# Four-layer graph network forward pass over 128 graphs of 64 nodes

A Trainium2 kernel in Tile, and a series of changes to it. Each change is traced through the code, then its result is given.

The kernel handles 128 graphs in eight groups of sixteen, with two graphs stacked on the 128 partitions and eight pairs along the free dimension. `layer0` computes a filtered convolution over all edges of one group, and `layers123` runs a hyperbolic attention layer, a normalised convolution and a message layer on its output `x1`. Both are Python generators, and `interleave` alternates their steps so that `layer0` of group g + 1 is emitted between steps of `layers123` of group g. TensorE writes `pbig` (three slots of two banks) and `psm` (two slots of one bank), ScalarE and VectorE read them, GpSimd works on SBUF tiles, and DMAs move data through `sq_d` in DRAM. Semaphores come from the tracked reads and writes of each tile, and a tag's slot passes on when the earlier tile's last access is done.

## The inputs

The reference program's inputs, by name, type and shape:

~~~text
x: float32 [128, 64, 128]
adj: float32 [128, 64, 64]
L0_gnn_W1: float32 [128, 64]
L0_gnn_b1: float32 [128]
L0_gnn_W2: float32 [128, 128]
L0_gnn_b2: float32 [128]
L0_gnn_Wa: float32 [128, 128]
L0_gnn_Wd1: float32 [128, 128]
L0_gnn_bd1: float32 [128]
L0_gnn_Wd2: float32 [128, 128]
L0_gnn_bd2: float32 [128]
L1_gnn_W: float32 [128, 128]
L1_gnn_b_lin: float32 [128]
L1_gnn_att_w1: float32 [128, 256]
L1_gnn_att_b1: float32 [128]
L1_gnn_att_w2: float32 [1, 128]
L1_gnn_att_b2: float32 [1]
L1_gnn_mlp_w1: float32 [128, 256]
L1_gnn_mlp_b1: float32 [128]
L1_gnn_mlp_w2: float32 [128, 128]
L1_gnn_mlp_b2: float32 [128]
L2_gnn_W: float32 [128, 128]
L2_gnn_b: float32 [128]
L3_gnn_W_msg: float32 [256, 128]
L3_gnn_W_upd: float32 [256, 128]
~~~

## The kernel

This version passes the check below.

~~~python
import math
from contextlib import ExitStack
import numpy as np
import concourse.bass as bass
import concourse.tile as tile
from concourse import mybir
from concourse.masks import make_identity
from concourse._compat import with_exitstack
F32 = mybir.dt.float32
U32 = mybir.dt.uint32
I32 = mybir.dt.int32
AF = mybir.ActivationFunctionType
ALU = mybir.AluOpType
AX = mybir.AxisListType
B, N, D = 128, 64, 128
NG = 64
NP = 8
GROUPS = B // (2 * NP)
P = 128
LN2 = float(np.log(2.0))
WIDTH = np.float32(5.0) / np.float32(NG - 1)
COEFF = float(np.float32(-0.5) / (WIDTH * WIDTH))
EPS_LN = 1e-5
MIN_NORM2 = 1e-30
MAXNORM = 1.0 - 0.004
ATMAX = float(np.float32(1.0 - 1e-07))
OM_MIN = float(np.float32(1.0 - ATMAX * ATMAX))
EXP_MAX = float(2.0**60)
def interleave(*gens):
    gens = list(gens)
    while gens:
        gens = [g for g in gens if next(g, gens) is not gens]
@with_exitstack
def gnn_stack_kernel(ctx: ExitStack, tc: tile.TileContext, ins, out: bass.AP):
    nc = tc.nc
    PSUM = bass.MemoryType.PSUM
    const = ctx.enter_context(tc.tile_pool(name="const", bufs=1))
    pers = ctx.enter_context(tc.tile_pool(name="pers", bufs=2))
    l0 = ctx.enter_context(tc.tile_pool(name="l0", bufs=2))
    wide = ctx.enter_context(tc.tile_pool(name="wide", bufs=1))
    edge = ctx.enter_context(tc.tile_pool(name="edge", bufs=1))
    tiny = ctx.enter_context(tc.tile_pool(name="tiny", bufs=2))
    pbig = ctx.enter_context(tc.tile_pool(name="pbig", bufs=3, space=PSUM))
    psm = ctx.enter_context(tc.tile_pool(name="psm", bufs=2, space=PSUM))
    dram = ctx.enter_context(tc.tile_pool(name="dram", bufs=1, space=bass.MemoryType.DRAM))
    V, S, G, T = nc.vector, nc.scalar, nc.gpsimd, nc.tensor
    def bl(ap, n):
        return ap.unsqueeze(len(ap.shape)).to_broadcast([*ap.shape, n])
    def bm(ap, n):
        return ap.unsqueeze(1).to_broadcast([ap.shape[0], n, ap.shape[1]])
    ident = const.tile([P, P], F32, name="ident")
    make_identity(nc, ident)
    ident2 = const.tile([P, N], F32, name="ident2")
    V.tensor_tensor(ident2, ident[:, 0:N], ident[:, N:P], ALU.add)
    ones = const.tile([P, P], F32, name="ones")
    G.memset(ones, 1.0)
    nln2 = const.tile([P, P], F32, name="nln2")
    G.memset(nln2, -LN2)
    gi = const.tile([P, 1], I32, name="gi")
    G.iota(gi[0:NG, :], [[0, 1]], base=0, channel_multiplier=1)
    G.iota(gi[NG:P, :], [[0, 1]], base=0, channel_multiplier=1)
    noff = const.tile([P, 1], F32, name="noff")
    V.tensor_copy(noff, gi)
    V.tensor_scalar(noff, noff, -float(WIDTH), None, ALU.mult)
    def column(name):
        t = const.tile([P, 1], F32, name="c_" + name)
        nc.sync.dma_start(out=t, in_=ins[name].rearrange("(d o) -> d o", o=1))
        return t
    def row(name, dst=None):
        if dst is None:
            dst = const.tile([P, P], F32, name="r_" + name)
        nc.sync.dma_start(out=dst, in_=ins[name].partition_broadcast(P))
        return dst
    def transposed(src, dst, rows=P):
        ps = psm.tile([P, 512], F32, name="sm", tag="sm")
        T.transpose(ps[:rows, :P], src, ident)
        V.tensor_copy(dst, ps[:rows, :P])
    def weight_t(ap, name, dst=None):
        raw = wide.tile([P, P], F32, name="raw", tag="raw", bufs=2)
        nc.sync.dma_start(out=raw, in_=ap)
        if dst is None:
            dst = const.tile([P, P], F32, name=name)
        transposed(raw, dst)
        return dst, raw
    w1raw = wide.tile([P, P], F32, name="raw", tag="raw", bufs=2)
    nc.sync.dma_start(out=w1raw[:, 0:NG], in_=ins["L0_gnn_W1"])
    nc.sync.dma_start(out=w1raw[:, NG:P], in_=ins["L0_gnn_W1"])
    w1T = const.tile([P, P], F32, name="w1T")
    transposed(w1raw, w1T)
    b1 = column("L0_gnn_b1")
    waT, _ = weight_t(ins["L0_gnn_Wa"], "waT")
    wd1T, _ = weight_t(ins["L0_gnn_Wd1"], "wd1T")
    bd1 = column("L0_gnn_bd1")
    wd2T, _ = weight_t(ins["L0_gnn_Wd2"], "wd2T")
    w2T, w2raw = weight_t(ins["L0_gnn_W2"], "w2T")
    b2s = column("L0_gnn_b2")
    w2sum = const.tile([P, 1], F32, name="w2sum")
    V.tensor_reduce(w2sum, w2raw, AX.X, ALU.add)
    V.scalar_tensor_tensor(b2s, w2sum, -LN2, b2s, ALU.mult, ALU.add)
    bd2s = row("L0_gnn_bd2")
    ps = psm.tile([P, 512], F32, name="sm", tag="sm")
    T.matmul(ps[:, :P], lhsT=nln2, rhs=wd2T, start=True, stop=True)
    V.tensor_tensor(bd2s, ps[:, :P], bd2s, ALU.add)
    wlinT, _ = weight_t(ins["L1_gnn_W"], "wlinT")
    attT = const.tile([P, 2 * P], F32, name="attT")
    weight_t(ins["L1_gnn_att_w1"][:, P:2 * P], None, attT[:, 0:P])
    weight_t(ins["L1_gnn_att_w1"][:, 0:P], None, attT[:, P:2 * P])
    ab1 = column("L1_gnn_att_b1")
    ab2 = const.tile([P, 1], F32, name="ab2")
    nc.sync.dma_start(out=ab2, in_=ins["L1_gnn_att_b2"].partition_broadcast(P))
    zw2 = const.tile([P, 63], F32, name="zw2")
    G.memset(zw2, 0.0)
    nc.sync.dma_start(out=zw2[:, 31:32], in_=ins["L1_gnn_att_w2"].rearrange("o d -> d o"))
    m1aT, _ = weight_t(ins["L1_gnn_mlp_w1"][:, 0:P], "m1aT")
    m1bT, _ = weight_t(ins["L1_gnn_mlp_w1"][:, P:2 * P], "m1bT")
    mb1 = column("L1_gnn_mlp_b1")
    m2T, _ = weight_t(ins["L1_gnn_mlp_w2"], "m2T")
    mb2 = row("L1_gnn_mlp_b2")
    hb = row("L1_gnn_b_lin")
    hb2 = const.tile([P, P], F32, name="hb2")
    hbn = const.tile([P, 4], F32, name="hbn")
    V.tensor_tensor(hb2, hb, hb, ALU.mult)
    V.tensor_reduce(hbn[:, 0:1], hb2, AX.X, ALU.add)
    V.tensor_scalar(hbn[:, 0:1], hbn[:, 0:1], MIN_NORM2, None, ALU.max)
    S.activation(hbn[:, 0:1], hbn[:, 0:1], AF.Sqrt)
    S.activation(hbn[:, 1:2], hbn[:, 0:1], AF.Tanh)
    V.tensor_scalar(hbn[:, 1:2], hbn[:, 1:2], MAXNORM, None, ALU.min)
    V.reciprocal(hbn[:, 2:3], hbn[:, 0:1])
    V.tensor_tensor(hbn[:, 1:2], hbn[:, 1:2], hbn[:, 2:3], ALU.mult)
    V.tensor_scalar(hb, hb, hbn[:, 1:2], None, ALU.mult)
    V.tensor_tensor(hb2, hb, hb, ALU.mult)
    hby2 = const.tile([P, 1], F32, name="hby2")
    V.tensor_reduce(hby2, hb2, AX.X, ALU.add)
    w2g = const.tile([P, P], F32, name="w2g")
    nc.sync.dma_start(out=w2g, in_=ins["L2_gnn_W"])
    b2g = row("L2_gnn_b")
    wmsg = const.tile([P, 2 * P], F32, name="wmsg")
    nc.sync.dma_start(out=wmsg.rearrange("d (s u) -> d s u", s=2),
                      in_=ins["L3_gnn_W_msg"].rearrange("(s d) u -> d s u", s=2))
    wupd = const.tile([P, 2, P], F32, name="wupd")
    nc.sync.dma_start(out=wupd, in_=ins["L3_gnn_W_upd"].rearrange("(s d) u -> d s u", s=2))
    adjbds, tqbds = [], []
    for k in range(2):
        adjbds.append(const.tile([P, NP, P], F32, name=f"adjbd{k}"))
        G.memset(adjbds[k], 0.0)
    tqbds.append(const.tile([P, NP, P], F32, name="tqbd"))
    G.memset(tqbds[0], 0.0)
    x_d, adj_d = ins["x"], ins["adj"]
    sq_d = dram.tile([B, N * N], F32, name="sq_d")
    state = {"ev": 0}
    def evac(dst, src):
        state["ev"] ^= 1
        if state["ev"]:
            S.copy(dst, src)
        else:
            V.tensor_copy(dst, src)
    def wtile(name, bufs=None):
        return wide.tile([P, NP, D], F32, name=name, tag=name, **({"bufs": bufs} if bufs else {}))
    def etile(name):
        return edge.tile([P, NP, N], F32, name=name, tag=name)
    def ttile(name, *shape):
        return tiny.tile([P, *(shape or (NP,))], F32, name=name, tag=name)
    def transposes(dst, src):
        for h in range(NP // 4):
            pt = psm.tile([P, 4, P], F32, name="sm", tag="sm")
            for k in range(4):
                T.transpose(pt[:, k, :], src[:, 4 * h + k, :], ident)
            evac(dst[:, 4 * h:4 * h + 4, :], pt)
    def nodes_mm(lhsT, rhs, done):
        for h in range(NP // 4):
            pt = psm.tile([P, 4, P], F32, name="sm", tag="sm")
            for k in range(4):
                p = 4 * h + k
                T.matmul(pt[:, k, :], lhsT=lhsT(p), rhs=rhs(p), start=True, stop=True)
            done(h, pt)
    def half(t, h):
        return t[:, 4 * h:4 * h + 4]
    def reduce_d(dst, src):
        V.tensor_reduce(dst, src, AX.X, ALU.add)
    def layernorm(x, xm, rstd, tmp):
        m = ttile("ln_m")
        reduce_d(m, x)
        V.tensor_scalar(m, m, 1.0 / D, None, ALU.mult)
        V.tensor_tensor(xm, x, bl(m, D), ALU.subtract)
        S.activation(tmp, xm, AF.Square)
        v = ttile("ln_v")
        reduce_d(v, tmp)
        V.tensor_scalar(v, v, 1.0 / D, EPS_LN, ALU.mult, ALU.add)
        S.activation(v, v, AF.Sqrt)
        V.reciprocal(rstd, v)
    def relu_scaled(dst, xm, r):
        V.scalar_tensor_tensor(dst, xm, 0.0, bl(r, D), ALU.max, ALU.mult)
    def series(r, s, z, mask, poly):
        V.tensor_scalar(poly, z, 1.0 / 11, 1.0 / 9, ALU.mult, ALU.add)
        for c in (1.0 / 7, 1.0 / 5, 1.0 / 3, 1.0):
            V.tensor_tensor(poly, poly, z, ALU.mult)
            V.tensor_scalar(poly, poly, c, None, ALU.add)
        V.tensor_scalar(mask, z, 0.01, None, ALU.is_lt)
        V.copy_predicated(r, mask.bitcast(U32), poly)
    def artanh_ratio(r, s):
        lp, lm = ttile("at_p"), ttile("at_m")
        S.activation(lp, s, AF.Ln, bias=1.0, scale=1.0)
        S.activation(lm, s, AF.Ln, bias=1.0, scale=-1.0)
        z, rs, mask = ttile("at_z"), ttile("at_r"), ttile("at_k")
        V.tensor_tensor(lp, lp, lm, ALU.subtract)
        V.reciprocal(rs, s)
        V.scalar_tensor_tensor(r, lp, 0.5, rs, ALU.mult, ALU.mult)
        V.tensor_tensor(z, s, s, ALU.mult)
        series(r, s, z, mask, lm)
    def norm_of(n, n2):
        V.tensor_scalar(n, n2, MIN_NORM2, None, ALU.max)
        S.activation(n, n, AF.Sqrt)
    def exp_ln_set():
        tc.keep_in_program_order(S.preload_act_table_set("natural_log_exp_and_others"))
    def softplus(dst, pre, bias, e, l):
        S.activation(e, pre, AF.Exp, bias=bias)
        V.tensor_scalar(e, e, EXP_MAX, None, ALU.min)
        S.activation(l, e, AF.Ln, bias=1.0)
        V.scalar_tensor_tensor(dst, pre, bias, l, ALU.add, ALU.max)
    def load(g):
        x = pers.tile([P, NP, D], F32, name="x", tag="x")
        adj = pers.tile([P, NP, N], F32, name="adj", tag="adj", bufs=3)
        gs = slice(2 * NP * g, 2 * NP * (g + 1))
        nc.sync.dma_start(out=adj, in_=adj_d[gs].rearrange("(p b) i j -> (b i) p j", b=2))
        nc.sync.dma_start(out=x, in_=x_d[gs].rearrange("(p b) i d -> (b i) p d", b=2))
        asq = wide.tile([P, NP, N], F32, name="asq", tag="asq")
        G.tensor_tensor(asq, adj, adj, ALU.mult)
        nc.sync.dma_start(
            out=sq_d[gs].rearrange("(p b) (i j) -> (b i) p j", b=2, i=N), in_=asq)
        return {"x": x, "adj": adj}
    def layer0(g, st):
        x = st["x"]
        xm, tmp, rstd = wtile("a0"), wtile("a1"), ttile("rstd0")
        layernorm(x, xm, rstd, tmp)
        relu_scaled(tmp, xm, rstd)
        hT = wtile("a2")
        transposes(hT, tmp)
        rfT = wtile("a0")
        for h in range(2):
            pt = psm.tile([P, 4, P], F32, name="sm", tag="sm")
            T.matmul(pt.rearrange("f k n -> f (k n)"), lhsT=waT,
                     rhs=half(hT, h).rearrange("d k n -> d (k n)"), start=True, stop=True)
            evac(half(rfT, h), pt)
        yT = wtile("a1")
        exp_ln_set()
        yield
        for b in range(2 * NP):
            bb = 2 * NP * g + b
            e = l0.tile([P, 2048], F32, name="e", tag="e")
            flat = adj_d[bb].rearrange("(h i) j -> h (i j)", h=2)
            for h in range(2):
                nc.sync.dma_start(out=e[NG * h:NG * h + NG, :], in_=flat[h].partition_broadcast(NG))
            sqv = sq_d[bb].rearrange("(h k c) -> h k c", h=2, k=4)
            S.activation(e, e, AF.Square, bias=noff)
            S.activation(e, e, AF.Exp, scale=COEFF)
            rfb = rfT[:, b // 2, N * (b % 2):N * (b % 2) + N]
            yb = yT[:, b // 2, N * (b % 2):N * (b % 2) + N].rearrange("f (h k i) -> f k h i", h=2, k=4)
            for k in range(4):
                ra = l0.tile([P, 2, 512], F32, name="ra", tag="ra", bufs=3)
                nc.sync.dma_start(out=ra, in_=sqv[:, k, :].partition_broadcast(P))
                rav = ra.rearrange("f h (i j) -> f (h i) j", j=N)
                G.tensor_tensor(rav, rav, bm(rfb, 16), ALU.mult)
                pre = pbig.tile([P, 2, 512], F32, name="big", tag="big")
                for h in range(2):
                    T.matmul(pre[:, h, :], lhsT=w1T[NG * h:NG * h + NG, :],
                             rhs=e[NG * h:NG * h + NG, 512 * k:512 * k + 512], start=True, stop=True)
                ex = l0.tile([P, 2, 512], F32, name="ex", tag="ex")
                sp = l0.tile([P, 2, 512], F32, name="sp", tag="sp")
                softplus(sp, pre, b1, ex, ex)
                wf = pbig.tile([P, 2, 512], F32, name="big", tag="big")
                for h in range(2):
                    T.matmul(wf[:, h, :], lhsT=w2T, rhs=sp[:, h, :], start=True, stop=True)
                V.scalar_tensor_tensor(sp, wf, b2s, ra, ALU.add, ALU.mult)
                V.tensor_reduce(yb[:, k], sp.rearrange("f h (i j) -> f h i j", i=8), AX.X, ALU.add)
                yield
        pre = pbig.tile([P, 2, 512], F32, name="big", tag="big")
        for h in range(2):
            T.matmul(pre[:, h, :], lhsT=wd1T, rhs=half(yT, h).rearrange("f k n -> f (k n)"),
                     start=True, stop=True)
        ex = l0.tile([P, 2, 512], F32, name="ex", tag="ex")
        sp = l0.tile([P, 2, 512], F32, name="sp", tag="sp")
        softplus(sp, pre, bd1, ex, ex)
        spn = sp.rearrange("d h (k n) -> d (h k) n", k=4)
        xb = wtile("a2")
        G.tensor_tensor(xb, x, bm(bd2s, NP), ALU.add)
        x1 = pers.tile([P, NP, D], F32, name="x1", tag="x1")
        nodes_mm(lambda p: spn[:, p, :], lambda p: wd2T,
                 lambda h, pt: V.tensor_tensor(half(x1, h), pt, half(xb, h), ALU.add))
        st["x1"] = x1
        yield
    def layers123(g, st):
        x1, adj, adjbd = st["x1"], st["adj"], adjbds[g % 2]
        gs = slice(2 * NP * g, 2 * NP * (g + 1))
        halves = adj_d[gs].rearrange("(p b) i j -> b i p j", b=2)
        for b in range(2):
            nc.sync.dma_start(out=adjbd[N * b:N * b + N, :, N * b:N * b + N], in_=halves[b])
        xm, tmp, rstd = wtile("b0"), wtile("b1"), ttile("rstd1")
        layernorm(x1, xm, rstd, tmp)
        h1 = wtile("b2")
        relu_scaled(h1, xm, rstd)
        hT = wtile("b3")
        transposes(hT, h1)
        yield
        mx = wtile("b0")
        nodes_mm(lambda p: hT[:, p, :], lambda p: wlinT, lambda h, pt: evac(half(mx, h), pt))
        n2 = ttile("n2", 2, NP)
        mhb = ttile("mhb")
        S.activation(tmp, h1, AF.Square)
        reduce_d(n2[:, 0], tmp)
        S.activation(h1, mx, AF.Square)
        reduce_d(n2[:, 1], h1)
        G.tensor_tensor(tmp, mx, bm(hb, NP), ALU.mult)
        reduce_d(mhb, tmp)
        nn = ttile("nn", 2, NP)
        norm_of(nn, n2)
        xn, mxn = nn[:, 0], nn[:, 1]
        s, r = ttile("s"), ttile("r")
        V.tensor_scalar(s, xn, ATMAX, None, ALU.min)
        artanh_ratio(r, s)
        rr = ttile("rr", 2, NP)
        V.reciprocal(rr, nn)
        arg = ttile("arg")
        V.tensor_tensor(arg, r, s, ALU.mult)
        V.tensor_tensor(arg, arg, rr[:, 0], ALU.mult)
        V.tensor_tensor(arg, arg, mxn, ALU.mult)
        t = ttile("t")
        S.activation(t, arg, AF.Tanh)
        yield
        V.tensor_scalar(t, t, MAXNORM, None, ALU.min)
        V.tensor_tensor(t, t, rr[:, 1], ALU.mult)
        xx, xy, den, ca, cc = (ttile(n) for n in ("xx", "xy", "den", "ca", "cc"))
        def mobius(xx, xy, y2):
            V.tensor_scalar(ca, xy, 2.0, 1.0, ALU.mult, ALU.add)
            if isinstance(y2, tuple):
                V.tensor_scalar(den, xx, y2[0], None, ALU.mult)
                V.tensor_tensor(den, den, ca, ALU.add)
                V.tensor_scalar(ca, ca, y2[0], None, ALU.add)
            else:
                V.tensor_tensor(den, xx, y2, ALU.mult)
                V.tensor_tensor(den, den, ca, ALU.add)
                V.tensor_tensor(ca, ca, y2, ALU.add)
            V.tensor_scalar(den, den, 1e-15, None, ALU.max)
            V.reciprocal(den, den)
            V.tensor_tensor(ca, ca, den, ALU.mult)
            V.tensor_scalar(cc, xx, -1.0, 1.0, ALU.mult, ALU.add)
            V.tensor_tensor(cc, cc, den, ALU.mult)
        V.tensor_tensor(xy, mhb, t, ALU.mult)
        V.tensor_tensor(xx, n2[:, 1], t, ALU.mult)
        V.tensor_tensor(xx, xx, t, ALU.mult)
        mobius(xx, xy, (hby2,))
        V.tensor_tensor(ca, ca, t, ALU.mult)
        V.tensor_tensor(mx, mx, bl(ca, D), ALU.mult)
        G.tensor_tensor(tmp, bm(hb, NP), bl(cc, D), ALU.mult)
        V.tensor_tensor(mx, mx, tmp, ALU.add)
        hn2, hn, sc = ttile("hn2"), ttile("hn"), ttile("sc")
        def proj_scale(v, tmp):
            S.activation(tmp, v, AF.Square)
            reduce_d(hn2, tmp)
            norm_of(hn, hn2)
            V.reciprocal(sc, hn)
            V.tensor_scalar(sc, sc, MAXNORM, 1.0, ALU.mult, ALU.min)
        proj_scale(mx, tmp)
        hh = wtile("hh")
        V.tensor_tensor(hh, mx, bl(sc, D), ALU.mult)
        h2, beta = ttile("h2"), ttile("beta")
        S.activation(tmp, hh, AF.Square)
        reduce_d(h2, tmp)
        V.tensor_scalar(beta, h2, -1.0, 1.0, ALU.mult, ALU.add)
        transposes(hT, hh)
        hsq = h1
        S.activation(hsq, hT, AF.Square)
        yield
        U, Sx = wtile("U"), wtile("Sx")
        for q in range(NP // 2):
            pt = psm.tile([P, 2, 2 * P], F32, name="sm", tag="sm")
            for k in range(2):
                T.matmul(pt[:, k, :], lhsT=hT[:, 2 * q + k, :], rhs=attT, start=True, stop=True)
            evac(U[:, 2 * q:2 * q + 2, :], pt[:, :, 0:P])
            evac(Sx[:, 2 * q:2 * q + 2, :], pt[:, :, P:2 * P])
        gram, R = etile("gram"), etile("R")
        def blocks(dst, h, pt):
            for b in range(2):
                evac(half(dst, h)[N * b:N * b + N], pt[N * b:N * b + N, :, N * b:N * b + N])
        nodes_mm(lambda p: hT[:, p, :], lambda p: hT[:, p, :], lambda h, pt: blocks(gram, h, pt))
        for h in range(2):
            pt = psm.tile([P, 4, P], F32, name="sm", tag="sm")
            T.matmul(pt.rearrange("f k n -> f (k n)"), lhsT=ones,
                     rhs=half(hsq, h).rearrange("d k n -> d (k n)"), start=True, stop=True)
            blocks(R, h, pt)
        yield
        h2b, betab = bl(h2, N), bl(beta, N)
        e1, e2, e3, e4 = etile("e1"), etile("e2"), etile("e3"), etile("e4")
        bR = etile("bR")
        V.scalar_tensor_tensor(e1, gram, -2.0, R, ALU.mult, ALU.add)
        G.tensor_tensor(e2, R, h2b, ALU.mult)
        V.scalar_tensor_tensor(e2, gram, -2.0, e2, ALU.mult, ALU.add)
        V.tensor_scalar(e2, e2, 1.0, 1e-15, ALU.add, ALU.max)
        V.reciprocal(e2, e2)
        G.tensor_tensor(e3, e1, h2b, ALU.add)
        V.scalar_tensor_tensor(e3, e3, 0.0, e2, ALU.max, ALU.mult)
        V.tensor_scalar(bR, R, -1.0, 1.0, ALU.mult, ALU.add)
        G.tensor_tensor(e4, bR, betab, ALU.mult)
        V.tensor_tensor(e4, e4, e2, ALU.mult)
        V.tensor_scalar(e4, e4, OM_MIN, None, ALU.max)
        rt, lp, mask = etile("rt"), etile("lp"), etile("mask")
        V.tensor_scalar(rt, e3, MIN_NORM2, None, ALU.max)
        S.activation(rt, rt, AF.Sqrt)
        V.tensor_scalar(rt, rt, ATMAX, None, ALU.min)
        S.activation(lp, rt, AF.Ln, bias=1.0)
        S.activation(e4, e4, AF.Ln)
        yield
        V.scalar_tensor_tensor(lp, e4, -0.5, lp, ALU.mult, ALU.add)
        V.reciprocal(rt, rt)
        V.tensor_tensor(rt, lp, rt, ALU.mult)
        series(rt, None, e3, mask, lp)
        V.tensor_tensor(rt, rt, e2, ALU.mult)
        qT, qn, pn, pq = etile("qT"), etile("qn"), etile("pn"), etile("pq")
        V.tensor_tensor(qT, rt, bR, ALU.mult)
        V.tensor_tensor(qT, qT, bR, ALU.mult)
        V.tensor_tensor(qn, rt, betab, ALU.mult)
        V.scalar_tensor_tensor(pn, e1, 1.0, qn, ALU.add, ALU.mult)
        V.tensor_scalar(pn, pn, -1.0, None, ALU.mult)
        V.tensor_tensor(qn, qn, betab, ALU.mult)
        idb = bm(ident2, NP)
        G.tensor_tensor(pq, qn, idb, ALU.mult)
        V.tensor_tensor(pq, pq, pn, ALU.add)
        G.tensor_tensor(e4, pq, idb, ALU.mult)
        cs = ttile("cs")
        reduce_d(cs, e4)
        xself = wtile("xself")
        V.tensor_tensor(xself, hh, bl(cs, D), ALU.mult)
        V.tensor_tensor(Sx, Sx, bl(cs, D), ALU.mult)
        yield
        att = etile("att")
        for p in range(NP):
            pa = psm.tile([P, 512], F32, name="sm", tag="sm")
            for io in range(8):
                if io % 4 == 0:
                    lt = edge.tile([P, 32, N], F32, name="lt", tag="lt", bufs=2)
                    here = slice(8 * io, 8 * io + 32)
                    G.tensor_tensor(lt, bm(ident2, 32), bl(qT[:, p, here], N), ALU.mult)
                    V.copy_predicated(lt, bl(ident2[:, here].bitcast(U32), N), bm(pq[:, p, :], 32))
                pre = pbig.tile([P, 2, 512], F32, name="big", tag="big")
                for what in range(2):
                    for b in range(2):
                        rows = slice(N * b, N * b + N)
                        if what == 0:
                            T.matmul(pre[:, b, :], lhsT=U[rows, p, :], rhs=lt[rows, 8 * (io % 4):8 * (io % 4) + 8, :],
                                     start=True, stop=False)
                        else:
                            T.matmul(pre[:, b, :], lhsT=Sx[rows, p, :],
                                     rhs=bl(ident2[rows, 8 * io:8 * io + 8], N), start=False, stop=True)
                a = edge.tile([P, 2, 512], F32, name="a", tag="a", bufs=2)
                S.activation(a, pre, AF.Silu, bias=ab1)
                for b in range(2):
                    c = 8 * b + io
                    q, rr_ = c // 4, c % 4
                    T.matmul(pa[32 * q:32 * q + 32, :], lhsT=zw2[:, 31 - rr_:63 - rr_], rhs=a[:, b, :],
                             start=(rr_ == 0), stop=(rr_ == 3))
                yield
            asb = edge.tile([P, 512], F32, name="asb", tag="asb", bufs=2)
            V.tensor_copy(asb, pa)
            for q in range(4):
                nc.sync.dma_start(
                    out=att[32 * q:32 * q + 32, p, :],
                    in_=asb[32 * q:32 * q + 4, :].rearrange("r (i j) -> r i j", j=N))
        S.activation(att, att, AF.Sigmoid, bias=ab2)
        V.tensor_tensor(att, att, adj, ALU.mult)
        G.tensor_tensor(e1, att, pn, ALU.mult)
        tp = ttile("tp")
        reduce_d(tp, e1)
        V.tensor_tensor(qn, att, qn, ALU.mult)
        G.tensor_tensor(e1, idb, bl(tp, N), ALU.mult)
        tqbd = tqbds[0]
        for b in range(2):
            rows = slice(N * b, N * b + N)
            V.tensor_tensor(tqbd[rows, :, rows], qn[rows], e1[rows], ALU.add)
        tqT, supT = wtile("b0"), wtile("b1")
        transposes(tqT, tqbd)
        nodes_mm(lambda p: hh[:, p, :], lambda p: tqT[:, p, :], lambda h, pt: evac(half(supT, h), pt))
        xsT = wtile("b0")
        transposes(xsT, xself)
        hid = wtile("b2")
        for h in range(2):
            pt = psm.tile([P, 4, P], F32, name="sm", tag="sm")
            fl = pt.rearrange("f k n -> f (k n)")
            T.matmul(fl, lhsT=m1aT, rhs=half(xsT, h).rearrange("d k n -> d (k n)"), start=True, stop=False)
            T.matmul(fl, lhsT=m1bT, rhs=half(supT, h).rearrange("d k n -> d (k n)"), start=False, stop=True)
            S.activation(half(hid, h), pt, AF.Silu, bias=mb1)
        yield
        G.tensor_tensor(xself, xself, bm(mb2, NP), ALU.add)
        u = wtile("b0")
        nodes_mm(lambda p: hid[:, p, :], lambda p: m2T,
                 lambda h, pt: V.tensor_tensor(half(u, h), pt, half(xself, h), ALU.add))
        un2, un, uh, k_ = ttile("un2"), ttile("un"), ttile("uh"), ttile("k_")
        tmp = wtile("b1")
        S.activation(tmp, u, AF.Square)
        reduce_d(un2, tmp)
        tmp2 = wtile("b2")
        G.tensor_tensor(tmp2, u, hh, ALU.mult)
        reduce_d(uh, tmp2)
        norm_of(un, un2)
        rb = ttile("rb")
        V.tensor_scalar(rb, beta, 1e-15, None, ALU.max)
        V.reciprocal(rb, rb)
        V.tensor_tensor(rb, rb, un, ALU.mult)
        S.activation(k_, rb, AF.Tanh)
        yield
        V.reciprocal(un, un)
        V.tensor_tensor(k_, k_, un, ALU.mult)
        V.tensor_tensor(xy, uh, k_, ALU.mult)
        V.tensor_tensor(un2, un2, k_, ALU.mult)
        V.tensor_tensor(un2, un2, k_, ALU.mult)
        mobius(h2, xy, un2)
        V.tensor_tensor(cc, cc, k_, ALU.mult)
        V.tensor_tensor(u, u, bl(cc, D), ALU.mult)
        G.tensor_tensor(tmp, hh, bl(ca, D), ALU.mult)
        V.tensor_tensor(u, u, tmp, ALU.add)
        proj_scale(u, tmp)
        pn_ = ttile("pn_")
        V.tensor_tensor(pn_, hn, sc, ALU.mult)
        V.tensor_scalar(s, pn_, ATMAX, 1e-15, ALU.min, ALU.max)
        artanh_ratio(r, s)
        V.tensor_tensor(r, r, sc, ALU.mult)
        V.tensor_tensor(u, u, bl(r, D), ALU.mult)
        S.activation(u, u, AF.Silu)
        yield
        S.activation(tmp, u, AF.Square)
        reduce_d(un2, tmp)
        norm_of(un, un2)
        S.activation(k_, un, AF.Tanh)
        V.tensor_scalar(k_, k_, MAXNORM, None, ALU.min)
        V.reciprocal(un, un)
        V.tensor_tensor(k_, k_, un, ALU.mult)
        x2 = wtile("U")
        V.tensor_tensor(u, u, bl(k_, D), ALU.mult)
        V.tensor_tensor(x2, u, x1, ALU.add)
        yield
        xm, tmp, rstd = wtile("b0"), wtile("b1"), ttile("rstd2")
        layernorm(x2, xm, rstd, tmp)
        dn = ttile("dn")
        reduce_d(dn, adj)
        V.tensor_scalar(dn, dn, 1e-8, None, ALU.add)
        S.activation(dn, dn, AF.Sqrt)
        V.reciprocal(dn, dn)
        V.tensor_tensor(rstd, rstd, dn, ALU.mult)
        hs = wtile("b2")
        relu_scaled(hs, xm, rstd)
        adjT = wtile("b3")
        transposes(adjT, adjbd)
        deg = ttile("deg")
        reduce_d(deg, adjT)
        sT = wtile("b0")
        nodes_mm(lambda p: hs[:, p, :], lambda p: adjT[:, p, :], lambda h, pt: evac(half(sT, h), pt))
        G.tensor_tensor(x2, x2, bm(b2g, NP), ALU.add)
        x3 = wtile("Sx")
        nodes_mm(lambda p: sT[:, p, :], lambda p: w2g,
                 lambda h, pt: V.tensor_tensor(half(x3, h), pt, bl(half(dn, h), D), ALU.mult))
        V.tensor_tensor(x3, x3, x2, ALU.add)
        yield
        xm, tmp, rstd = wtile("b0"), wtile("b1"), ttile("rstd3")
        layernorm(x3, xm, rstd, tmp)
        h3 = wtile("b2")
        relu_scaled(h3, xm, rstd)
        h3T = wtile("b3")
        transposes(h3T, h3)
        ind, rdeg = ttile("ind"), ttile("rdeg")
        V.tensor_scalar(ind, deg, 0.0, None, ALU.is_gt)
        V.tensor_scalar(rdeg, deg, 1.0, None, ALU.max)
        V.reciprocal(rdeg, rdeg)
        V.tensor_tensor(rdeg, rdeg, ind, ALU.mult)
        xs, xr = wtile("b0"), wtile("b1")
        for q in range(NP // 2):
            pt = psm.tile([P, 2, 2 * P], F32, name="sm", tag="sm")
            for k in range(2):
                T.matmul(pt[:, k, :], lhsT=h3T[:, 2 * q + k, :], rhs=wmsg, start=True, stop=True)
            two = slice(2 * q, 2 * q + 2)
            S.copy(xs[:, two, :], pt[:, :, 0:P])
            V.tensor_tensor(xr[:, two, :], pt[:, :, P:2 * P], bl(ind[:, two], D), ALU.mult)
        msg = wtile("b2")
        nodes_mm(lambda p: adjbd[:, p, :], lambda p: xs[:, p, :],
                 lambda h, pt: V.tensor_tensor(half(msg, h), pt, bl(half(rdeg, h), D), ALU.mult))
        V.tensor_tensor(msg, msg, xr, ALU.add)
        msgT = wtile("b0")
        transposes(msgT, msg)
        y = wtile("b1")
        for h in range(2):
            pt = psm.tile([P, 4, P], F32, name="sm", tag="sm")
            for k in range(4):
                p = 4 * h + k
                T.matmul(pt[:, k, :], lhsT=h3T[:, p, :], rhs=wupd[:, 0, :], start=True, stop=False)
                T.matmul(pt[:, k, :], lhsT=msgT[:, p, :], rhs=wupd[:, 1, :], start=False, stop=True)
            V.tensor_tensor(half(y, h), pt, half(x3, h), ALU.add)
        gs = slice(2 * NP * g, 2 * NP * (g + 1))
        nc.sync.dma_start(out=out[gs].rearrange("(p b) i d -> (b i) p d", b=2), in_=y)
        yield
    sts = [load(0)]
    interleave(layer0(0, sts[0]))
    sts.append(load(1))
    for g in range(GROUPS):
        if g + 2 < GROUPS:
            sts.append(load(g + 2))
        gens = [layers123(g, sts[g])]
        if g + 1 < GROUPS:
            gens.append(layer0(g + 1, sts[g + 1]))
        interleave(*gens)
_INS = ["x", "adj", "L0_gnn_W1", "L0_gnn_b1", "L0_gnn_W2", "L0_gnn_b2", "L0_gnn_Wa", "L0_gnn_Wd1",
        "L0_gnn_bd1", "L0_gnn_Wd2", "L0_gnn_bd2", "L1_gnn_W", "L1_gnn_b_lin", "L1_gnn_att_w1",
        "L1_gnn_att_b1", "L1_gnn_att_w2", "L1_gnn_att_b2", "L1_gnn_mlp_w1", "L1_gnn_mlp_b1",
        "L1_gnn_mlp_w2", "L1_gnn_mlp_b2", "L2_gnn_W", "L2_gnn_b", "L3_gnn_W_msg", "L3_gnn_W_upd"]
def kernel(**inputs):
    import concourse.bacc as _bacc
    from concourse.bass_utils import run_bass_kernel_spmd as _run
    nc = _bacc.Bacc("TRN2", target_bir_lowering=False, num_devices=1)
    arrays, args = {}, {}
    for name in _INS:
        a = np.ascontiguousarray(inputs[name])
        arrays[f"in_{name}_dram"] = a
        args[name] = nc.dram_tensor(
            f"in_{name}_dram", a.shape, mybir.dt.from_np(a.dtype), kind="ExternalInput").ap()
    out = nc.dram_tensor("out_0_dram", (B, N, D), F32, kind="ExternalOutput").ap()
    with tile.TileContext(nc) as tc:
        gnn_stack_kernel(tc, args, out)
    r = _run(nc, [arrays], core_ids=[0])
    return r.results[0]["out_0_dram"]
~~~

## The check

Each version is built for the chip and then run in the instruction-level simulator with its race detector on. The run must end, and the outputs must be finite and agree with the reference within bounds. A version can fail by a data race (a PSUM bank conflict among them), a semaphore race, a deadlock, NaN or inf, wrong values, a read of memory that it has not written, or a refusal by the build. The simulator fills memory that was never written with NaN and refuses most reads of bytes that still belong to an earlier tile. Tile gives a tile its slot at its first write; tiles of one tag take their slots in the order in which the code first writes them, while other ready work may be reordered; a deadlock over slots is found when the kernel is built.

## Change 1, to the kernel above

~~~diff
--- before.py
+++ after.py
@@ -26,10 +26,19 @@
 ATMAX = float(np.float32(1.0 - 1e-07))
 OM_MIN = float(np.float32(1.0 - ATMAX * ATMAX))
 EXP_MAX = float(2.0**60)
-def interleave(*gens):
-    gens = list(gens)
-    while gens:
-        gens = [g for g in gens if next(g, gens) is not gens]
+def interleave(a, b, na, nb):
+    done = 0
+    for i in range(na):
+        if next(a, "end") == "end":
+            break
+        want = (i + 1) * nb // na
+        while done < want:
+            next(b, None)
+            done += 1
+    for _ in a:
+        pass
+    for _ in b:
+        pass
 @with_exitstack
 def gnn_stack_kernel(ctx: ExitStack, tc: tile.TileContext, ins, out: bass.AP):
     nc = tc.nc
@@ -214,22 +223,24 @@
         tc.keep_in_program_order(S.preload_act_table_set("natural_log_exp_and_others"))
     def softplus(dst, pre, bias, e, l):
         S.activation(e, pre, AF.Exp, bias=bias)
-        V.tensor_scalar(e, e, EXP_MAX, None, ALU.min)
+        G.tensor_scalar(e, e, EXP_MAX, 0.0, ALU.min, ALU.max)
         S.activation(l, e, AF.Ln, bias=1.0)
         V.scalar_tensor_tensor(dst, pre, bias, l, ALU.add, ALU.max)
-    def load(g):
+    def layer0(g, st):
         x = pers.tile([P, NP, D], F32, name="x", tag="x")
-        adj = pers.tile([P, NP, N], F32, name="adj", tag="adj", bufs=3)
+        adj = pers.tile([P, NP, N], F32, name="adj", tag="adj")
+        adjbd = adjbds[g % 2]
         gs = slice(2 * NP * g, 2 * NP * (g + 1))
         nc.sync.dma_start(out=adj, in_=adj_d[gs].rearrange("(p b) i j -> (b i) p j", b=2))
         nc.sync.dma_start(out=x, in_=x_d[gs].rearrange("(p b) i d -> (b i) p d", b=2))
+        halves = adj_d[gs].rearrange("(p b) i j -> b i p j", b=2)
+        for b in range(2):
+            nc.sync.dma_start(out=adjbd[N * b:N * b + N, :, N * b:N * b + N], in_=halves[b])
         asq = wide.tile([P, NP, N], F32, name="asq", tag="asq")
         G.tensor_tensor(asq, adj, adj, ALU.mult)
         nc.sync.dma_start(
             out=sq_d[gs].rearrange("(p b) (i j) -> (b i) p j", b=2, i=N), in_=asq)
-        return {"x": x, "adj": adj}
-    def layer0(g, st):
-        x = st["x"]
+        yield
         xm, tmp, rstd = wtile("a0"), wtile("a1"), ttile("rstd0")
         layernorm(x, xm, rstd, tmp)
         relu_scaled(tmp, xm, rstd)
@@ -286,14 +297,10 @@
         x1 = pers.tile([P, NP, D], F32, name="x1", tag="x1")
         nodes_mm(lambda p: spn[:, p, :], lambda p: wd2T,
                  lambda h, pt: V.tensor_tensor(half(x1, h), pt, half(xb, h), ALU.add))
-        st["x1"] = x1
+        st.update(x1=x1, adj=adj, adjbd=adjbd)
         yield
     def layers123(g, st):
-        x1, adj, adjbd = st["x1"], st["adj"], adjbds[g % 2]
-        gs = slice(2 * NP * g, 2 * NP * (g + 1))
-        halves = adj_d[gs].rearrange("(p b) i j -> b i p j", b=2)
-        for b in range(2):
-            nc.sync.dma_start(out=adjbd[N * b:N * b + N, :, N * b:N * b + N], in_=halves[b])
+        x1, adj, adjbd = st["x1"], st["adj"], st["adjbd"]
         xm, tmp, rstd = wtile("b0"), wtile("b1"), ttile("rstd1")
         layernorm(x1, xm, rstd, tmp)
         h1 = wtile("b2")
@@ -457,13 +464,13 @@
                     q, rr_ = c // 4, c % 4
                     T.matmul(pa[32 * q:32 * q + 32, :], lhsT=zw2[:, 31 - rr_:63 - rr_], rhs=a[:, b, :],
                              start=(rr_ == 0), stop=(rr_ == 3))
-                yield
             asb = edge.tile([P, 512], F32, name="asb", tag="asb", bufs=2)
             V.tensor_copy(asb, pa)
             for q in range(4):
                 nc.sync.dma_start(
                     out=att[32 * q:32 * q + 32, p, :],
                     in_=asb[32 * q:32 * q + 4, :].rearrange("r (i j) -> r i j", j=N))
+            yield
         S.activation(att, att, AF.Sigmoid, bias=ab2)
         V.tensor_tensor(att, att, adj, ALU.mult)
         G.tensor_tensor(e1, att, pn, ALU.mult)
@@ -594,16 +601,12 @@
         gs = slice(2 * NP * g, 2 * NP * (g + 1))
         nc.sync.dma_start(out=out[gs].rearrange("(p b) i d -> (b i) p d", b=2), in_=y)
         yield
-    sts = [load(0)]
-    interleave(layer0(0, sts[0]))
-    sts.append(load(1))
     for g in range(GROUPS):
-        if g + 2 < GROUPS:
-            sts.append(load(g + 2))
-        gens = [layers123(g, sts[g])]
-        if g + 1 < GROUPS:
-            gens.append(layer0(g + 1, sts[g + 1]))
-        interleave(*gens)
+        st = {}
+        for _ in layer0(g, st):
+            pass
+        for _ in layers123(g, st):
+            pass
 _INS = ["x", "adj", "L0_gnn_W1", "L0_gnn_b1", "L0_gnn_W2", "L0_gnn_b2", "L0_gnn_Wa", "L0_gnn_Wd1",
         "L0_gnn_bd1", "L0_gnn_Wd2", "L0_gnn_bd2", "L1_gnn_W", "L1_gnn_b_lin", "L1_gnn_att_w1",
         "L1_gnn_att_b1", "L1_gnn_att_w2", "L1_gnn_att_b2", "L1_gnn_mlp_w1", "L1_gnn_mlp_b1",
~~~

The change runs layer0 and layers123 of each group one after the other, moves the loads and the adjbd writes into layer0, gives adj two buffers, rewrites interleave, and moves the softplus clamp to GpSimd with a second max against 0.0. Two things are to be checked: whether every operand of the G.tensor_scalar clamp lies in SBUF, and whether each adjbds[g % 2] rewrite follows the last read by its earlier group.

`softplus` receives `ex` for both `e` and `l`. That tile comes from the `l0` pool, which names no space and so lies in SBUF. The line `G.tensor_scalar(e, e, EXP_MAX, 0.0, ALU.min, ALU.max)` reads and writes this tile alone. The PSUM tile `pre` is read by `S.activation` and `V.scalar_tensor_tensor`. The Trainium skill's page on PSUM bars GpSimd from that memory, and no clamp operand lies there. An exponential is never negative, so the max against 0.0 changes no value.

Each of the two `adjbds` tiles is cleared once by `G.memset`. Group g writes its two diagonal blocks in `layer0` and reads the tile last in the `msg` products through `adjbd[:, p, :]`. The loop emits `layer0` and `layers123` of a group whole before the next group. The rewrite by group g + 2 therefore stands after that read, and the tracked dependency makes its DMA wait. The off-diagonal blocks stay zero. `st.update(x1=x1, adj=adj, adjbd=adjbd)` runs before `layers123` begins, so every lookup finds its tile.

Verdict: it passes the check.

Result: the version passed the check.

## Change 2, on top of change 1

~~~diff
--- before.py
+++ after.py
@@ -246,7 +246,7 @@
         relu_scaled(tmp, xm, rstd)
         hT = wtile("a2")
         transposes(hT, tmp)
-        rfT = wtile("a0")
+        rfT = wtile("rfT")
         for h in range(2):
             pt = psm.tile([P, 4, P], F32, name="sm", tag="sm")
             T.matmul(pt.rearrange("f k n -> f (k n)"), lhsT=waT,
~~~

The change gives rfT a tag of its own in the wide pool, where it previously shared the tag a0 with xm. Two things are to be checked: whether the pools still fit in a partition of SBUF with the added rfT slot, and whether the first writes and releases under a0 and a1 can all be ordered when a0 holds only xm.

`wtile` allocates [P, NP, D] in four-byte elements, 8 × 128 × 4 bytes or 4 KiB per partition, and each `wtile` tag here has one slot in `wide`. The new tag raises `wide` from 47 to 51 KiB. The others are `const` at about 25, `pers` at 20, `l0` at 44, `edge` at 58 and `tiny` under 3. The sum is about 201 KiB, below the roughly 208 KiB that the Trainium skill's page on SBUF gives as usable. The pools fit.

Under `a0`, `xm` is first written by the subtraction in `layernorm` and last read by `relu_scaled`. Under `a1`, `tmp` is last read by `transposes(hT, tmp)`, before the first `yb` write begins `yT`, and `yT` is last read by the `wd1T` matmuls. All of these precede the next group's `xm` and `tmp` in the code, and none needs a tile of that next group. `rfT` is last read by the multiply at b = 15, k = 3, before the next group's `rfT`. Program order itself is a valid slot schedule, so no circle can form.

Verdict: it passes the check.

Result: the version passed the check.

## Change 3, on top of change 1

~~~diff
--- before.py
+++ after.py
@@ -252,7 +252,7 @@
             T.matmul(pt.rearrange("f k n -> f (k n)"), lhsT=waT,
                      rhs=half(hT, h).rearrange("d k n -> d (k n)"), start=True, stop=True)
             evac(half(rfT, h), pt)
-        yT = wtile("a1")
+        yT = wtile("yT")
         exp_ln_set()
         yield
         for b in range(2 * NP):
~~~

The change gives yT a tag of its own in the wide pool, where it previously shared the tag a1 with the layernorm's tmp. Two things are to be checked: whether the yb writes cover all of yT before the wd1T matmuls read it, and whether the pools fit in a partition of SBUF with the added yT slot.

`yT` holds 8 × 128 = 1,024 elements per partition. For each b from 0 to 15, `yb` selects 64 of them: pair `b // 2`, columns from `N * (b % 2)`. The rearrangement with h = 2 and k = 4 leaves i = 8, so `yb[:, k]` names 2 × 8 = 16 elements. `V.tensor_reduce(yb[:, k], ...)` reduces `sp` over j and yields the same 2 × 8. Sixteen graphs times four k times 16 elements is 1,024, each named once. The `wd1T` matmuls read `half(yT, h)` after the loop, and their tracked dependencies on the 64 reductions order them. No element of the fresh slot is read unwritten.

The new tag adds one 4 KiB slot, taking `wide` from 47 to 51 KiB. With `const` at about 25, `pers` 20, `l0` 44, `edge` 58 and `tiny` under 3, the sum is about 201 KiB of roughly 208 usable. The next group's first `yT` write follows this group's `wd1T` matmuls in the code, so one slot is enough.

Verdict: it passes the check.

Result: the version passed the check.

## Change 4, on top of change 1

~~~diff
--- before.py
+++ after.py
@@ -292,7 +292,7 @@
         sp = l0.tile([P, 2, 512], F32, name="sp", tag="sp")
         softplus(sp, pre, bd1, ex, ex)
         spn = sp.rearrange("d h (k n) -> d (h k) n", k=4)
-        xb = wtile("a2")
+        xb = wtile("a0")
         G.tensor_tensor(xb, x, bm(bd2s, NP), ALU.add)
         x1 = pers.tile([P, NP, D], F32, name="x1", tag="x1")
         nodes_mm(lambda p: spn[:, p, :], lambda p: wd2T,
~~~

The change allocates xb under the tag a0, which xm and rfT use, instead of the tag a2, which hT uses. Two things are to be checked: whether the last read of rfT in the edge loop can finish before xb takes the a0 slot, and whether the next group's xm takes that slot only after both x1 additions have read xb.

`rfT` is read once per k in `G.tensor_tensor(rav, rav, bm(rfb, 16), ALU.mult)`, 64 times in a group, the last at b = 15, k = 3. That read needs `ra`, filled by a DMA from `sq_d`, and `rfT`; neither depends on `xb`. The first write of `xb` stands after the loop, so in `a0` the tiles come in the order `xm`, `rfT`, `xb`. `xm` ends at `relu_scaled`, before `rfT` begins. The slot passes to `xb` after the last multiply, and all three tiles have the same 4 KiB shape.

`xb` is read by the two additions `V.tensor_tensor(half(x1, h), pt, half(xb, h), ALU.add)`, for h = 0 and 1. They need `pt`, `xb` and an `x1` slot. With two `x1` slots, the one needed was last read by `x2` of group g − 2. The next group's `xm` is written in `layer0` of g + 1, which is emitted after all of `layers123` of g. It takes the slot when both additions are done, and neither addition waits for it.

Verdict: it passes the check.

Result: the version passed the check.

## Change 5, on top of change 2

~~~diff
--- before.py
+++ after.py
@@ -252,7 +252,7 @@
             T.matmul(pt.rearrange("f k n -> f (k n)"), lhsT=waT,
                      rhs=half(hT, h).rearrange("d k n -> d (k n)"), start=True, stop=True)
             evac(half(rfT, h), pt)
-        yT = wtile("a1")
+        yT = wtile("yT")
         exp_ln_set()
         yield
         for b in range(2 * NP):
@@ -261,16 +261,18 @@
             flat = adj_d[bb].rearrange("(h i) j -> h (i j)", h=2)
             for h in range(2):
                 nc.sync.dma_start(out=e[NG * h:NG * h + NG, :], in_=flat[h].partition_broadcast(NG))
-            sqv = sq_d[bb].rearrange("(h k c) -> h k c", h=2, k=4)
+            a2 = l0.tile([P, N, N], F32, name="a2bc", tag="a2bc")
+            nc.sync.dma_start(out=a2.rearrange("f i j -> f (i j)"), in_=sq_d[bb].partition_broadcast(P))
             S.activation(e, e, AF.Square, bias=noff)
             S.activation(e, e, AF.Exp, scale=COEFF)
             rfb = rfT[:, b // 2, N * (b % 2):N * (b % 2) + N]
             yb = yT[:, b // 2, N * (b % 2):N * (b % 2) + N].rearrange("f (h k i) -> f k h i", h=2, k=4)
+            a2v = a2.rearrange("f (h k i) j -> f k h (i j)", h=2, k=4)
             for k in range(4):
-                ra = l0.tile([P, 2, 512], F32, name="ra", tag="ra", bufs=3)
-                nc.sync.dma_start(out=ra, in_=sqv[:, k, :].partition_broadcast(P))
-                rav = ra.rearrange("f h (i j) -> f (h i) j", j=N)
-                G.tensor_tensor(rav, rav, bm(rfb, 16), ALU.mult)
+                ra = l0.tile([P, 2, 8, N], F32, name="ra", tag="ra")
+                for h in range(2):
+                    G.tensor_tensor(ra[:, h], a2[:, 32 * h + 8 * k:32 * h + 8 * k + 8, :],
+                                    bm(rfb, 8), ALU.mult)
                 pre = pbig.tile([P, 2, 512], F32, name="big", tag="big")
                 for h in range(2):
                     T.matmul(pre[:, h, :], lhsT=w1T[NG * h:NG * h + NG, :],
~~~

The change gives yT its own tag, loads each graph's squared adjacency as one broadcast tile a2bc, and builds a four-dimensional ra from slices of it in place of a DMA per k. Two things are to be checked: whether the l0 pool with a2bc fits in SBUF beside the other pools, and whether the shape of ra agrees with wf and sp in V.scalar_tensor_tensor.

`a2` is [P, 64, 64] in four-byte elements, 16 KiB per partition, and `l0` gives its tag two slots, 32 KiB. `e` takes 16 KiB, and `ra`, `ex` and `sp` take 8 KiB each with two slots, so `l0` grows to 72 KiB. `wide` goes from 51 to 55 KiB with the tag `yT`. With `const` at about 25 and `pers` at 20, about 172 KiB are placed before `edge`. The Trainium skill's page on SBUF leaves roughly 208 KiB usable, so about 36 remain. `edge` needs fifteen `etile` tags of 2 KiB, 30 in all, plus 16 for `lt`, 8 for `a` and 4 for `asb`: 58 KiB. The pool `edge` cannot be placed.

`ra` is now [P, 2, 8, N], while `wf` and `sp` are [P, 2, 512]. Each holds 1,024 elements per partition, and 8 × 64 = 512 keeps the same h, i, j order, so the elements correspond one to one although the ranks differ. The memory decides: 58 KiB do not go into 36, and the build stops at `edge`.

Verdict: the build refuses it.

Result: the version was refused by the build.

~~~text
ValueError: Not enough space for pool "edge" with 58 kb per partition, max_allocated=0 in MemoryType.SB. There was 36 kb per partition left
  Pool allocated at kernel.py:50
  line 628, in kernel: gnn_stack_kernel(tc, args, out)
~~~
